# A change to a kernel

A Trainium2 kernel in raw Bass. Each change is traced through the code before it is run; then its result is given, and at the end why.

## The inputs

The reference program's inputs, by name, type and shape:

~~~text
L0_attn_x: float32 [2, 1024, 128]
L0_attn_Wq: float32 [128, 128]
L0_attn_bq: float32 [128]
L0_attn_Wk: float32 [128, 128]
L0_attn_bk: float32 [128]
L0_attn_Wv: float32 [128, 128]
L0_attn_bv: float32 [128]
L0_attn_Wa: float32 [16, 128]
L0_attn_ba: float32 [16]
L0_attn_Wb: float32 [16, 128]
L0_attn_bb: float32 [16]
L0_attn_conv_q: float32 [128, 1, 4]
L0_attn_conv_k: float32 [128, 1, 4]
L0_attn_conv_v: float32 [128, 1, 4]
L0_attn_Wo: float32 [128, 128]
L0_attn_bo: float32 [128]
L0_ffn_w_gate: float32 [352, 128]
L0_ffn_w_up: float32 [352, 128]
L0_ffn_w_down: float32 [128, 352]
L1_attn_Wqkv: float32 [128, 384]
L1_attn_bqkv: float32 [384]
L1_attn_Wproj: float32 [128, 128]
L1_attn_bproj: float32 [128]
L1_ffn_gate_w: float32 [128, 8]
L1_ffn_sh_gate: float32 [128, 256]
L1_ffn_sh_up: float32 [128, 256]
L1_ffn_sh_down: float32 [256, 128]
L1_ffn_rt_gate: float32 [8, 128, 256]
L1_ffn_rt_up: float32 [8, 128, 256]
L1_ffn_rt_down: float32 [8, 256, 128]
~~~

## The kernel

This version passes the check below. Parts that the changes do not touch are left out, as marked.

~~~python
import concourse.bass as bass
from concourse import mybir
from contextlib import ExitStack
F32 = mybir.dt.float32
BF16 = mybir.dt.bfloat16
I32 = mybir.dt.int32
ALU = mybir.AluOpType
ACT = mybir.ActivationFunctionType
AX = mybir.AxisListType
BATCH, SEQ, D = 2, 1024, 128
TOKENS = BATCH * SEQ
P = 128
TILES = TOKENS // P
BANK = 512
# ... lines 15 to 22 left out
SLOTS = TILES + EXPERTS
WIDE_ROW = D + 4
def wait(eng, sem, value):
    if not isinstance(value, int) or value > 0:
        eng.wait_ge(sem, value)
class Chain:
    def __init__(self, eng, sem):
        self.eng, self.sem, self.n = eng, sem, 0
# ... lines 31 to 34 left out
    def link(self, instruction):
        self.mark(instruction)
        self.eng.wait_ge(self.sem, self.n)
# ... lines 38 to 53 left out
    def sb(self, name, shape, dt=F32, ctx=None):
        return (ctx or self.ctx).enter_context(self.nc.sbuf_tensor(name, shape, dt))
    def ps(self, name, shape, dt=F32, ctx=None):
# ... lines 57 to 72 left out
class Norm:
# ... lines 74 to 85 left out
    def on_vector_stats(self, ch):
# ... lines 87 to 92 left out
        nc.vector.scalar_tensor_tensor(tmp[:, 4, :], tmp[:, 3, :], D / 4, tmp[:, 2, :], ALU.mult, ALU.add).then_inc(self.s_var, 1)
    def on_scalar(self, act):
        act.preload_act_table(ACT.Sqrt)
        act.wait_ge(self.s_var, 1)
        self.nc.scalar.activation(self.std[:, :], self.tmp[:, 4, :], ACT.Sqrt, bias=self.k.eps[:, 0:1], scale=1.0 / D).then_inc(self.s_std, 1)
# ... lines 98 to 100 left out
    def on_vector_apply(self, dve, at=0, count=TILES):
        dve.wait_ge(self.s_rstd, 1)
        for t in range(at, at + count):
            self.nc.vector.tensor_scalar(self.xn[:, t, :], self.k.x[:, t, :], self.mean[:, t:t + 1],
                                         self.rstd[:, t:t + 1], ALU.subtract, ALU.mult).then_inc(self.s_xn, 1)
class Quant:
# ... lines 107 to 119 left out
    def on_vector(self, ch, src, slot, s_y):
# ... lines 121 to 127 left out
        nc.vector.scalar_tensor_tensor(self.y[:, slot, :], xs, ONE_BELOW, magic, ALU.mult, ALU.add).then_inc(s_y, 1)
# ... lines 129 to 133 left out
class Prepare:
# ... lines 135 to 190 left out
    def on_scalar(self, act):
# ... lines 192 to 196 left out
        nc.scalar.copy(k.down_wT[0:KT[2][1], 2, :], self.turned[2][0:KT[2][1], 2 * D:3 * D]).then_inc(self.s_ready, 1)
def fp4_ffn(k, tag, a, rows_drams=None, moe=None, delta=None):
    nc = k.nc
    PAIRS = TILES // 2
# ... lines 201 to 203 left out
    with ExitStack() as ctx:
# ... lines 205 to 222 left out
        with nc.Block() as block:
# ... lines 224 to 232 left out
            def _(dve):
                chx, chh = Chain(dve, s_xdve), Chain(dve, s_hdve)
                def quantise_x(g):
                    wait(dve, ln.s_xn, (g + 1) * XTILES)
                    wait(dve, s_xq, g - 1)
                    qx.on_vector(chx, ln.xn[:, g * XTILES:(g + 1) * XTILES, :].rearrange("p t c -> p (t c)"), g % 2, s_xy)
                def quantise_h(j):
# ... lines 240 to 242 left out
                    wait(dve, s_hq, j - 1)
                    qh.on_vector(chh, h[:, :, :].rearrange("p s c -> p (s c)"), j % 2, s_hy)
                def residual(j):
                    dve.wait_ge(s_yd, j + 1)
                    xs = k.x[:, 2 * j:2 * j + 2, :].rearrange("p t c -> p (t c)")
                    nc.vector.scalar_tensor_tensor(xs, y[:, j % 2, 0:2 * D], 0.5, xs, ALU.mult, ALU.add).then_inc(s_res, 1)
# ... lines 249 to 275 left out
            def _(pool):
                def finish_x(g):
# ... lines 278 to 280 left out
                    wait(pool, s_xtp, g - 1)
                    qx.on_gpsimd_scale(xq[:, g % 2, :], g % 2).then_inc(s_xq, 1)
                def finish_h(j):
# ... lines 284 to 286 left out
                    wait(pool, s_tp, j)
# ... lines 288 to 299 left out
            def _(pe):
                def turn_x(g, evicted):
                    pe.wait_ge(s_xq, g + 1)
                    wait(pe, s_hqT, evicted)
                    wait(pe, s_xqT, g - 1)
# ... lines 305 to 307 left out
                def gate_up(j):
                    pe.wait_ge(s_xqT, j // 2 + 1)
                    wait(pe, s_h, j)
# ... lines 311 to 315 left out
                def turn_h(j):
                    pe.wait_ge(s_hq, j + 1)
                    pe.wait_ge(s_xqT, XG if j > 1 else XG - 1)
                    wait(pe, s_hqT, j)
# ... lines 320 to 323 left out
                def project(j):
                    pe.wait_ge(s_hqT, j + 1)
                    wait(pe, s_res, j - 1)
# ... lines 327 to 350 left out
            def _(act):
                def columns(g):
                    act.wait_ge(s_xtp, g + 1)
                    nc.scalar.copy(xqT[:, g * XTILES * P:(g + 1) * XTILES * P], tp[:, g % 2, :]).then_inc(s_xqT, 1)
                def gate(j):
                    act.wait_ge(s_gu, j + 1)
                    wait(act, s_h, j)
                    nc.scalar.activation(silu[:, :, :], gu[:, :, 0, 0:FF], ACT.Silu).then_inc(s_silu, 1)
                def hidden_columns(j):
                    act.wait_ge(s_tp, j + 1)
                    wait(act, s_yd, j)
                    nc.scalar.copy(hqT[:, :, 0:2, :].rearrange("p s t c -> p s (t c)"), tp[:, :, 0:2 * P])
                    nc.scalar.copy(hqT[0:KT[2][1], :, 2, :], tp[0:KT[2][1], :, 2 * P:3 * P]).then_inc(s_hqT, 1)
# ... lines 364 to 378 left out
HEADS = 16
DH = D // HEADS
TAPS = 4
CHUNK = 32
CHUNKS = SEQ // CHUNK
NC = BATCH * CHUNKS
PAIRS = CHUNK // 2
NORM_EPS = 1e-6
class Delta:
# ... lines 388 to 396 left out
        self.bias = k.sb("d_bias", [P, 5], ctx=ctx)
# ... lines 398 to 404 left out
    def on_sync(self, sp, w):
        for m, name in enumerate("qkv"):
            sp.dma_start(self.wT[:, m, :], w[f"w{name}T"]).then_inc(self.s_w, 16)
            sp.dma_start(self.bias[:, m:m + 1], w[f"b{name}"]).then_inc(self.s_w, 16)
            sp.dma_start(self.taps[:, m, :], w[f"conv_{name}"]).then_inc(self.s_w, 16)
        for m, name in enumerate("ab"):
            sp.dma_start(self.gT[:, m, :], w[f"w{name}T"]).then_inc(self.s_w, 16)
            sp.dma_start(self.bias[:, 3 + m:4 + m], w[f"b{name}"]).then_inc(self.s_w, 16)
        sp.dma_start(self.woT[:, :], w["woT"]).then_inc(self.s_w, 16)
        sp.dma_start(self.bo[:, :], w["bo"].to_broadcast([P, P])).then_inc(self.s_w, 16)
    def on_gpsimd(self, pool):
# ... lines 416 to 421 left out
        nc.gpsimd.affine_select(out=heads(self.same_head), in_=heads(self.same_head), compare_op=ALU.is_ge, fill=0.0, base=0,
                                pattern=[[-DH, HEADS], [0, DH]], channel_multiplier=1).then_inc(self.s_mask, 1)
        pool.wait_ge(self.s_mask, 3)
        nc.gpsimd.affine_select(out=heads(self.same_head), in_=heads(self.same_head), compare_op=ALU.is_ge, fill=0.0,
                                base=DH - 1, pattern=[[DH, HEADS], [0, DH]], channel_multiplier=-1).then_inc(self.s_mask, 1)
    def on_vector(self, dve):
# ... lines 428 to 430 left out
        nc.vector.tensor_reduce(self.channel[:, :], k.ident[:, :].rearrange("p (h e) -> p e h", e=DH), AX.X,
                                ALU.add).then_inc(self.s_maskv, 1)
# ... lines 433 to 437 left out
def delta_attention(k, delta):
    with ExitStack() as ctx:
# ... lines 440 to 445 left out
        with ExitStack() as inner:
# ... lines 447 to 451 left out
            first = k.sb("first", [P, PAIRS, DH, NC], ctx=inner)
# ... lines 453 to 458 left out
def delta_front(k, delta, qT, kT, decay, nab, bv):
# ... lines 460 to 462 left out
    NB = TOKENS // BANK
# ... lines 464 to 466 left out
    Q, K, V = 0, 1, 2
# ... lines 468 to 473 left out
    with ExitStack() as ctx:
# ... lines 475 to 495 left out
        with nc.Block() as block:
            @block.gpsimd
            def _(pool):
                nc.gpsimd.memset(pad[:, :, :, 0:LEAD], 0.0)
                nc.gpsimd.memset(pad[:, :, :, LEAD + SEQ:PAD], 0.0).then_inc(s_pad, 1)
# ... lines 501 to 506 left out
                for m in range(2):
                    nc.gpsimd.tensor_copy(gwide[:, m, :].rearrange("p (h d) -> p h d", d=DH),
                                          delta.gT[:, m, :].unsqueeze(2).to_broadcast([P, HEADS, DH])).then_inc(s_g, 1)
            @block.tensor
            def _(pe):
                def turn(g):
                    wait(pe, s_xT, g - 1)
# ... lines 514 to 517 left out
                def project(n):
                    m, c = PROJECTED[n]
                    wait(pe, s_xT, c + 1)
                    wait(pe, s_used, n - 3)
# ... lines 522 to 529 left out
                def value_conv(c):
                    b, o = c // PER_SEQ, c % PER_SEQ * BANK
                    pe.wait_ge(s_used, 2 * NB + PER_SEQ * (b + 1))
                    wait(pe, s_value, c - 1)
# ... lines 534 to 544 left out
                def key_factors(c):
                    pe.wait_ge(s_inv, 1)
                    wait(pe, s_fin, c - 1)
# ... lines 548 to 572 left out
            def _(act):
                def columns(g):
                    act.wait_ge(s_tp, g + 1)
                    nc.scalar.copy(xnT[:, g * BANK:(g + 1) * BANK], tp[:, g % 2, :]).then_inc(s_xT, 1)
                def projected(n):
# ... lines 578 to 580 left out
                    nc.scalar.activation(pad[:, m, b, LEAD + o:LEAD + o + BANK], ps[:, n % 4, :], ACT.Silu,
                                         bias=delta.bias[:, m:m + 1]).then_inc(s_used, 1)
# ... lines 583 to 595 left out
                def query(b):
                    act.wait_ge(s_cvq, b + 1)
                    to = qT[:, :, b * CHUNKS:(b + 1) * CHUNKS].rearrange("p t n -> p n t")
                    nc.scalar.activation(to, by_chunk(conv[:, Q, b, :]), ACT.Silu)
                def gate(n, to, bias):
                    act.wait_ge(s_pj, n + 1)
                    nc.scalar.activation(to, by_chunk(ps[:, n % 4, :]), ACT.Sigmoid, bias=bias).then_inc(s_used, 1)
# ... lines 603 to 631 left out
            def _(dve):
                ch = Chain(dve, s_dve)
                def tap(m, b, j):
                    dst, at = (conv_last[:, :], SEQ - BANK) if m == V else (conv[:, m, b, :], 0)
                    src, by = pad[:, m, b, at + j:SEQ + j], delta.taps[:, m, j:j + 1]
# ... lines 637 to 675 left out
def delta_scan(k, delta, hist, qT, kT, decay, nab, bv, qa, s1):
# ... lines 677 to 680 left out
    with ExitStack() as ctx:
# ... lines 682 to 711 left out
        with nc.Block() as block:
            @block.gpsimd
            def _(pool):
# ... lines 715 to 717 left out
                def decays(kind, p):
                    wait(pool, s_state[kind], p)
                    pool.wait_ge(s_aa, p + 1)
                    nc.gpsimd.tensor_tensor(decayed[:, kind], before(kind, p), spread(aa[:, p, :]), ALU.mult).then_inc(s_dec[kind], 1)
                def add_first(kind, p):
                    pool.wait_ge(s_dec[kind], p + 1)
                    pool.wait_ge(s_o1[kind], p + 1)
                    nc.gpsimd.tensor_tensor(decayed[:, kind], decayed[:, kind], outer1[:, kind], ALU.add).then_inc(s_added[kind], 1)
                nc.gpsimd.memset(start[:, OWN], 0.0).then_inc(s_init, 1)
                nc.gpsimd.tensor_copy(start[:, THROUGH], delta.channel[:, :].unsqueeze(2).to_broadcast([P, DH, NC])).then_inc(s_init, 1)
                def join_own(p):
                    pool.wait_ge(s_added[OWN], p + 1)
                    pool.wait_ge(s_o2[OWN], p + 1)
                    nc.gpsimd.tensor_tensor(hist[:, OWN, p], decayed[:, OWN], outer2_own[:, :, :], ALU.add).then_inc(s_state[OWN], 1)
# ... lines 732 to 745 left out
            def _(act):
                nc.scalar.copy(ga[:, :, 1, :], by_pair(decay[:, :, :])[:, :, 1, :]).then_inc(s_ga, 1)
                for p in range(PAIRS):
                    for kind in (THROUGH, OWN):
                        act.wait_ge(s_w[kind], p + 1)
                        nc.scalar.copy(s1[:, kind, p, :], sums[:, kind, 0, 0, :]).then_inc(s_kept[kind], 1)
# ... lines 752 to 759 left out
            def _(pe):
# ... lines 761 to 766 left out
                def add_rows(kind, p):
                    pe.wait_ge(s_prod[kind], p + 1)
                    wait(pe, s_kept[kind], p)
# ... lines 770 to 795 left out
            def _(dve):
                def product(kind, p):
                    dve.wait_ge(s_key, p + 1)
                    wait(dve, s_state[kind], p)
# ... lines 800 to 802 left out
                def weights(kind, p):
# ... lines 804 to 808 left out
                    if kind == OWN:
                        u = sums[:, kind, 2]
                        nc.vector.tensor_tensor(u, sums[:, kind, 1], bv[:, two, :], ALU.add).then_inc(s_ub, 1)
# ... lines 812 to 815 left out
                    nc.vector.tensor_tensor(wt[:, kind, 2, :], u[:, 1, :], wt[:, kind, 0, :], ALU.add).then_inc(s_w[kind], 1)
                def outers(kind, p):
# ... lines 818 to 821 left out
                    wait(dve, s_state[kind], p)
                    nc.vector.tensor_tensor(halves(second), halves(spread(wt[:, kind, 2, :])), key(p, 1),
                                            ALU.mult).then_inc(s_o2[kind], 1)
                def join_through(p):
                    dve.wait_ge(s_o2[THROUGH], p + 1)
                    dve.wait_ge(s_added[THROUGH], p + 1)
                    nc.vector.tensor_tensor(hist[:, THROUGH, p], decayed[:, THROUGH], outer2[:, THROUGH], ALU.add).then_inc(s_state[THROUGH], 1)
# ... lines 829 to 850 left out
                nc.vector.tensor_scalar(delta.q_norm[:, 1, :], delta.q_norm[:, 0, :], NORM_EPS, None, ALU.add).then_inc(s_qn, 1)
                dve.wait_ge(s_qn, 1)
                nc.vector.reciprocal(delta.q_scale[:, :], delta.q_norm[:, 1, :])
def delta_starts(k, delta, hist, first, qT, qa, nab, bv, decay, s1, qw, z, zT, za, zw):
# ... lines 855 to 858 left out
    with ExitStack() as ctx:
# ... lines 860 to 871 left out
        with nc.Block() as block:
            @block.gpsimd
            def _(pool):
                def first_weights(piece, step):
# ... lines 876 to 882 left out
                    elif step == 2:
                        pool.wait_ge(s_piece, 2 * piece + 1)
                        nc.gpsimd.tensor_tensor(own, own, of_first(bv[:, :, :]), ALU.add).then_inc(s_piece, 1)
# ... lines 886 to 895 left out
                nc.gpsimd.memset(first[:, 0], 0.0).then_inc(s_piece, 1)
# ... lines 897 to 929 left out
            def _(dve):
                def weigh_own(n):
                    p, second = n // 2, n % 2 or n == 2 * LAST
                    state = hist[:, 0, p]
                    to, by = (state, qT[:, 2 * p + 1, :]) if second else (first[:, p + 1], qa[:, p + 1, :])
# ... lines 935 to 947 left out
            def _(act):
                def transition(c):
                    if c >= 4:
                        act.wait_ge(s_chain, BATCH * (c - 3))
                    nc.scalar.copy(*spread(1, c)).then_inc(s_fin[1], 1)
                transition(0)
                transition(1)
                for c in range(CHUNKS):
# ... lines 956 to 960 left out
                    nc.scalar.copy(S[:, c % 2], psS[:, c % 2, 0:BATCH]).then_inc(s_S, 1)
                    if c - CHUNKS // 2 - 3 in EARLY_Z:
                        act.wait_ge(s_z, CHUNKS // 2)
                        nc.scalar.copy(*z_group(z, zT, c - CHUNKS // 2 - 3)).then_inc(s_early, 1)
def z_group(z, zT, c):
    at = slice(c * BANK // CHUNK, (c + 1) * BANK // CHUNK)
    return (zT[:, :, at].rearrange("p t n -> p n t"), z[:, c * BANK:(c + 1) * BANK].rearrange("p (n t) -> p n t", t=CHUNK))
def z_scaled(pool, k, zT, za, zw, decay, w1, c):
    at = slice(c * BANK // CHUNK, (c + 1) * BANK // CHUNK)
    first = lambda ap: ap[:, :, :].rearrange("p (q t) n -> p q t n", t=2)[:, :, 0, at]
# ... lines 971 to 974 left out
def delta_out(k, delta, hist, first, z, kT, decay, w1, qw, zT, za, zw, oT, spare):
    nc = k.nc
    NB = TOKENS // BANK
# ... lines 978 to 983 left out
    with ExitStack() as ctx:
# ... lines 985 to 994 left out
        with nc.Block() as block:
# ... lines 996 to 1002 left out
            def _(pe):
# ... lines 1004 to 1011 left out
                def dots(c):
                    to = z[:, c * BANK:c * BANK + BANK // 2]
                    nc.tensor.matmul(to, delta.same_head[:, :], qw[:, :, columns(c)], start=True, stop=False)
                    nc.tensor.matmul(to, delta.same_head[:, :], zw[:, :, columns(c)], start=False, stop=True).then_inc(s_dots, 1)
# ... lines 1016 to 1042 left out
            def _(dve):
                for n, c in enumerate(ORDER):
# ... lines 1045 to 1048 left out
                    if n >= 2:
                        wait(dve, s_o, n - 1)
# ... lines 1051 to 1053 left out
                    if n >= 1:
                        nc.vector.tensor_tensor(first[:, 1:, :, at], first[:, 1:, :, at], through[:, n % 2], ALU.add)
                        dve.wait_ge(s_weighed, n + 1)
                        nc.vector.tensor_tensor(hist[:, 0, :, :, at], hist[:, 0, :, :, at], late, ALU.add).then_inc(s_ready, 1)
# ... lines 1058 to 1061 left out
                    nc.vector.tensor_tensor(extra[:, n % 2, 0], extra[:, n % 2, 0], za[:, 0, at], ALU.add).then_inc(s_extra, 1)
# ... lines 1063 to 1071 left out
            def _(act):
                for c in LATE_Z:
                    nc.scalar.copy(*z_group(z, zT, c)).then_inc(s_z, 1)
                for n, c in enumerate(ORDER):
                    act.wait_ge(s_o, n + 1)
                    to = oT[:, c * BANK:(c + 1) * BANK].rearrange("p (n q t) -> p t q n", t=2, q=PAIRS)
# ... lines 1078 to 1120 left out
def moe_ffn(k, moe, rows_dram, result_dram, tag, out=None):
    with ExitStack() as ctx:
        which = k.sb(f"which{tag}", [P, SLOTS], I32, ctx=ctx)
        rows = k.sb(f"rows{tag}", [P, SLOTS, WIDE_ROW], ctx=ctx)
# ... lines 1125 to 1131 left out
def moe_front(k, moe, which, rows, rows_dram, s_rows, tag):
    nc = k.nc
    NB = TOKENS // BANK
    GROUP = BANK // P
    ET = [P, EXPERTS, TILES]
    with ExitStack() as ctx:
# ... lines 1138 to 1142 left out
        top, score, first, spot = (f(n, [P, TILES]) for n in ("top", "score", "first", "spot"))
# ... lines 1144 to 1162 left out
        with nc.Block() as block:
# ... lines 1164 to 1178 left out
            def _(pe):
# ... lines 1180 to 1190 left out
                def count():
# ... lines 1192 to 1232 left out
            def _(act):
                ln.on_scalar(act)
                act.preload_act_table(ACT.Sigmoid)
                for g in range(NB):
                    act.wait_ge(s_tp, g + 1)
                    nc.scalar.copy(xnT[:, g * BANK:(g + 1) * BANK], gu[:, g // 2, g % 2, :]).then_inc(s_xT, 1)
# ... lines 1239 to 1246 left out
            def _(dve):
# ... lines 1248 to 1253 left out
                def residual(c):
                    dve.wait_ge(s_y, c + 1)
                    xr = k.x[:, GROUP * c:GROUP * (c + 1), :].rearrange("p t c -> p (t c)")
                    nc.vector.scalar_tensor_tensor(xr, y[:, c % 2, :], 0.5, xr, ALU.mult, ALU.add).then_inc(s_res, 1)
# ... lines 1258 to 1306 left out
def moe_routed(k, moe, which, rows, result_dram, s_rows, tag, out):
    nc = k.nc
    with ExitStack() as ctx:
# ... lines 1310 to 1320 left out
        s_added, s_tx, s_xT, s_gu, s_silu, s_h, s_th, s_hT, s_y, s_res, s_stored, s_out = (k.sem(f"{n}{tag}") for n in names)
        s_back = [k.sem(f"s_back{n}{tag}") for n in range(4)]
        with nc.Block() as block:
            @block.sync
            def _(sp):
# ... lines 1326 to 1329 left out
                if out is not None:
                    for g in range(4):
                        sp.wait_ge(s_added, g + 1)
                        sp.dma_start(out.rearrange("b (t p) c -> p (b t) c", p=P)[:, 4 * g:4 * g + 4, :], k.x[:, 4 * g:4 * g + 4, :]
                                     ).then_inc(s_out, 16)
                    sp.wait_ge(s_out, 4 * 16)
            @block.tensor
            def _(pe):
                def to_columns(j):
# ... lines 1339 to 1341 left out
                    nc.tensor.transpose(tpx[:, j % 2, 0:P], rows[:, j, 0:D], k.ident[:, :]).then_inc(s_tx, 1)
# ... lines 1343 to 1381 left out
            def _(act):
                def columns(j):
# ... lines 1384 to 1386 left out
                    nc.scalar.copy(rowsT[:, j % 2, :], tpx[:, j % 2, 0:P]).then_inc(s_xT, 1)
                def hidden_columns(j):
# ... lines 1389 to 1391 left out
                    nc.scalar.copy(hT[:, j % 2, :], tph[:, j % 2, 0:INNER]).then_inc(s_hT, 1)
# ... lines 1393 to 1403 left out
            def _(dve):
# ... lines 1405 to 1416 left out
                for g in range(4):
                    dve.wait_ge(s_back[g], 16)
                    xr = k.x[:, 4 * g:4 * g + 4, :].rearrange("p t c -> p (t c)")
                    nc.vector.scalar_tensor_tensor(xr, back[:, 4 * g:4 * g + 4, :].rearrange("p t c -> p (t c)"), 0.5, xr,
                                                   ALU.mult, ALU.add).then_inc(s_added, 1)
# ... lines 1422 to 1425 left out
            def _(pool):
                for n in range(ROW_LOADS):
                    pool.wait_ge(s_rows[n], 16)
                for j in range(SLOTS):
                    pool.wait_ge(s_res, j + 1)
                    nc.gpsimd.indirect_dma_start(out=result_dram[:, :],
                                                 out_offset=bass.IndirectOffsetOnAxis(ap=rows[:, j, D:D + 1].bitcast(I32), axis=0),
# ... lines 1433 to 1439 stand in the diff
SCALE = float(DH) ** -0.5
MASKED = -1e30
BIG = 3e38
HALFQ = QT // 2
PLACE = [i if i < HALFQ else QT + HALFQ - 1 - i for i in range(QT)]
def queries_of(j, par):
    spots = sorted(PLACE[i] // 2 for i in range(j, QT) if PLACE[i] % 2 == par)
# ... lines 1447 to 1457 left out
MASKS = [[k for k, (j, par) in enumerate(item) if PLACE[j] % 2 == par] for item in ITEMS]
# ... lines 1459 to 1461 left out
GROUPS = ((0, 1), (1, 2), (2, 4), (4, 8), (8, 12), (12, 16))
EARLY = 3
def pieces_of(u):
    at, out = 0, []
# ... lines 1466 to 1496 left out
def causal_attention(k, w, parts_dram, tag="_c"):
    nc = k.nc
    NB = TOKENS // BANK
    NQK = 2 * NB
    RING = 4
    ring = ring_table()
    with ExitStack() as ctx:
        QA = k.sb("QA", [P, HEADS, SEQ], BF16, ctx=ctx)
        KA = k.sb("KA", [P, HEADS, SEQ], BF16, ctx=ctx)
        V = k.sb("V", [P, BATCH, QT, HEADS, DH + 1], ctx=ctx)
        wqkv = k.sb("c_wqkv", [P, 3 * D], ctx=ctx)
        wp = k.sb("c_wp", [P, D], ctx=ctx)
        bias = k.sb("c_bias", [P, 2], ctx=ctx)
# ... lines 1510 to 1516 left out
        rest = k.sb("qk_rest", [P, RING, BANK], ctx=ctx)
        parts = k.sb("qk_parts", [P, RING, PARTS, BANK], BF16, ctx=ctx)
# ... lines 1519 to 1524 left out
        ones = k.sb("c_ones", [PARTS, SEQ], BF16, ctx=ctx)
# ... lines 1526 to 1529 left out
        YT = k.sb("YT", [P, BATCH, SEQ], ctx=ctx)
        den = k.sb("c_den", [P, 2 * P], ctx=ctx)
        rec = k.sb("c_rec", [P, 2 * P], ctx=ctx)
        bank = k.ps("c_bank", [P, 8, BANK], ctx=ctx)
        ln = Norm(k, tag, ctx)
        O, tm = bank[:, 6, :], bank[:, 7, :].bitcast(BF16)
        (s_w, s_ldve, s_t, s_xT, s_qk, s_hi, s_rest, s_mid, s_lo, s_v, s_vcopy, s_set, s_fill, s_bias, s_ones, s_fresh) = (
            k.sem(n) for n in ("s_cw", "s_cldve", "s_ct", "s_cxT", "s_qk", "s_hi", "s_rest", "s_mid", "s_lo", "s_v",
                               "s_vcopy", "s_cset", "s_cfill", "s_cbias", "s_cones", "s_cfresh"))
        s_out = [k.sem(f"s_parts{r}") for r in range(RING)]
        s_gat = [k.sem(f"s_gather{g}") for g in range(len(GROUPS))]
        (s_mx, s_nm, s_neg, s_split, s_ms, s_tm, s_tme, s_row, s_st, s_pt, s_mk, s_av, s_ot, s_den, s_rec, s_bc, s_yn,
         s_y) = (
            k.sem(n) for n in ("s_mx", "s_nm", "s_neg", "s_split", "s_ms", "s_tm", "s_tme", "s_row", "s_st", "s_pt",
                               "s_mk", "s_av", "s_ot", "s_den", "s_crec", "s_bc", "s_yn", "s_cy"))
        s_yt = [k.sem("s_yt0"), k.sem("s_yt1")]
        s_sum = k.sem("s_csum")
        NOUT = 8
        def slot_of(x):
            return bank[:, 2 * ring[x][0]:2 * ring[x][0] + 2, :]
        def free_slot(eng, x):
# ... lines 1551 to 1556 stand in the diff
                sp.dma_start(wqkv[:, :], w["wqkv"]).then_inc(s_w, 16)
                for m in range(2):
                    sp.dma_start(bias[:, m:m + 1], w["bqkv"][m * D:(m + 1) * D].rearrange("(p a) -> p a", a=1)).then_inc(s_w, 16)
                sp.dma_start(wide[:, 0, :], w["bqkv"][2 * D:].rearrange("(a n) -> a n", a=1).to_broadcast([P, D])).then_inc(s_w, 16)
                sp.dma_start(wide[:, 1, :], w["bproj"].rearrange("(a n) -> a n", a=1).to_broadcast([P, D])).then_inc(s_w, 16)
                sp.dma_start(wp[:, :], w["wproj"]).then_inc(s_w, 16)
                sp.wait_ge(s_ones, 1)
                for b in range(BATCH):
                    o = HALFP * b + MAXROW
                    sp.dma_start(KA[o:o + PARTS, :, :], ones[:, :].unsqueeze(1).to_broadcast([PARTS, HEADS, SEQ])).then_inc(s_fill, 16)
# ... lines 1567 to 1587 stand in the diff
                        o = HALFP * b + MAXROW
                        sp.dma_start(QA[o:o + PARTS, h, :], nrows[b * PARTS * QT:(b + 1) * PARTS * QT, :]).then_inc(s_row, 16)
                def send_out(h):
                    sp.wait_ge(s_ot, h + 1)
                    for par in range(2):
                        for b in range(BATCH):
                            g = 2 * par + b
                            dst = YT[h * DH:(h + 1) * DH, b, :].rearrange("p (n two c) -> p two n c", two=2, c=P)[:, par]
                            sp.dma_start(dst, OT[32 * g:32 * g + DH, h % 2, :].rearrange("p (n c) -> p n c", c=P)).then_inc(s_yt[h % 2], 16)
                            sp.dma_start(den[h * DH + 2 * g:h * DH + 2 * g + 2, :], OT[32 * g + DH:32 * g + DH + 1, h % 2, :]
                                         ).then_inc(s_yt[h % 2], 16)
                rows = outs = 0
                for u in range(-1, HEADS * NST + 1):
# ... lines 1601 to 1607 stand in the diff
                        outs += 1
            @block.gpsimd
            def _(pool):
                nc.gpsimd.memset(ones[:, :], 1.0).then_inc(s_ones, 1)
                nc.gpsimd.memset(zeros[:, :], 0.0).then_inc(s_set, 1)
                nc.gpsimd.memset(zb[:, :], 0.0).then_inc(s_set, 1)
                nc.gpsimd.memset(fresh[:, :, :], -BIG).then_inc(s_fresh, 1)
                pool.wait_ge(s_fresh, 1)
                for p in range(HALFQ):
                    first = (2 * HALFQ + 1) * p
                    nc.gpsimd.memset(fresh[:, :, first], BIG).then_inc(s_fresh, 1)
                    nc.gpsimd.memset(fresh[:, :, first + p + 1], BIG).then_inc(s_fresh, 1)
                nc.gpsimd.memset(V[:, :, :, :, DH:DH + 1].rearrange("p b j h a -> p (b j h a)"), 1.0).then_inc(s_set, 1)
                nc.gpsimd.tensor_copy(sel[:, :, :, :], k.ident[:, :].rearrange("p (h s) -> p s h", s=DH).unsqueeze(3).to_broadcast(
                    [P, DH, HEADS, DH])).then_inc(s_set, 1)
                pool.wait_ge(s_set, 4)
                for n, base in enumerate((0, HALFP, -HALFP)):
# ... lines 1625 to 1629 left out
                for n, t in enumerate((idm, future)):
                    for half, s, shift in ((0, 0, 0), (0, 1, 1), (1, 0, 2), (1, 1, 0)):
                        at = slice(HALFP * half, HALFP * (half + 1))
                        nc.gpsimd.tensor_copy(t[at, s, :], shifted[at, 3 * n + shift, :]).then_inc(s_set, 1)
                def add_bias():
                    pool.wait_ge(s_w, 6 * 16)
                    pool.wait_ge(ln.s_xn, TILES)
                    nc.gpsimd.tensor_tensor(k.x[:, :, :], k.x[:, :, :], wide[:, 1, :].unsqueeze(1).to_broadcast([P, TILES, D]),
                                            ALU.add).then_inc(s_bias, 1)
                def split(h):
                    pool.wait_ge(s_neg, h + 1)
                    wait(pool, s_tm, h - 1)
# ... lines 1642 to 1647 left out
                    nc.gpsimd.tensor_tensor(q[:, :, 0, :], nm, z, ALU.add).then_inc(s_split, 1)
                    pool.wait_ge(s_split, 4 * h + 2)
                    nc.gpsimd.tensor_tensor(lf, nm, q[:, :, 0, :], ALU.subtract).then_inc(s_split, 1)
                    pool.wait_ge(s_split, 4 * h + 3)
                    nc.gpsimd.tensor_tensor(q[:, :, 1, :], lf, z, ALU.add).then_inc(s_split, 1)
                    pool.wait_ge(s_split, 4 * h + 4)
                    nc.gpsimd.tensor_tensor(q[:, :, 2, :], lf, q[:, :, 1, :], ALU.subtract).then_inc(s_ms, 1)
                def causal(u):
                    _, pieces = pieces_of(u)
                    starts = [pieces[m][3] + P * (PLACE[pieces[m][0]] // 2 - pieces[m][2]) for m in MASKS[u % NST]]
                    if starts:
                        pool.wait_ge(s_pt, u + 1)
                        for n, at in enumerate(starts):
# ... lines 1661 to 1664 left out
                rows = 0
                for u in range(-1, HEADS * NST):
                    while rows < (HEADS if u >= ENDED else maxima_due(u) // NMX):
                        split(rows)
                        if rows == 0:
                            add_bias()
                        rows += 1
                    if u >= 0:
                        causal(u)
            @block.vector
            def _(dve):
                ln.on_vector_stats(Chain(dve, s_ldve))
                ln.on_vector_rstd(dve)
# ... lines 1678 to 1684 stand in the diff
                    dve.wait_ge(s_hi, n + 1)
# ... lines 1686 to 1692 stand in the diff
                dve.wait_ge(s_set, 3)
                for g in range(4):
                    dve.wait_ge(s_v, g + 1)
                    b, j0 = g * 4 // QT, g * 4 % QT
                    nc.vector.tensor_tensor(V[:, b, j0:j0 + 4, :, 0:DH], bank[:, g, :].rearrange("p (j h d) -> p j h d", j=4, d=DH),
                                            wide[:, 0, :].rearrange("p (h d) -> p h d", d=DH).unsqueeze(1).to_broadcast([P, 4, HEADS, DH]),
                                            ALU.add).then_inc(s_vcopy, 1)
                dve.wait_ge(s_fresh, 1 + 2 * HALFQ)
                for m in range(HEADS * NMX):
                    h, n = m // NMX, m % NMX
                    if n == 0:
                        wait(dve, s_neg, h - 1)
# ... lines 1705 to 1707 left out
                    if n == NMX - 1:
                        dve.wait_ge(s_nm, m + 1)
                        wait(dve, s_ms, h - 1)
                        nc.vector.tensor_tensor_scan(runmax[:, h % 2].rearrange("p b n -> p (b n)"), fresh[:, :, :].rearrange("p b n -> p (b n)"),
                                                     blockmax[:, h % 2].rearrange("p b n -> p (b n)"), 0.0, ALU.max, ALU.min).then_inc(s_neg, 1)
                for r in range(2):
                    dve.wait_ge(s_yt[r], 16 * NOUT * HEADS // 2)
                nc.vector.reciprocal(rec[:, :], den[:, :]).then_inc(s_rec, 1)
                for b in range(BATCH):
                    for par in range(2):
# ... lines 1718 to 1720 left out
                        nc.vector.tensor_tensor(y, y, bank[:, g, :].rearrange("p (n c) -> p n c", c=P), ALU.mult).then_inc(s_yn, 1)
                dve.wait_ge(s_bias, 1)
                for g in range(4):
                    dve.wait_ge(s_y, g + 1)
                    xr = k.x[:, 4 * g:4 * g + 4, :].rearrange("p t c -> p (t c)")
                    nc.vector.tensor_tensor(xr, xr, bank[:, 4 + g, :], ALU.add).then_inc(s_sum, 1)
                    dve.wait_ge(s_sum, g + 1)
                    k.tile_stats(4 * g, 4)
            @block.scalar
            def _(act):
                def columns(c):
                    act.wait_ge(s_t, c + 1)
# ... lines 1733 to 1739 stand in the diff
                for n in range(NQK):
                    m, r = n % 2, n % RING
# ... lines 1742 to 1753 stand in the diff
                    nc.scalar.copy(nrows[:, :], tm[0:BATCH * PARTS * QT, 0:P]).then_inc(s_tme, 1)
                def copy_out(h):
                    act.wait_ge(s_av, (h + 1) * len(VALUES))
                    wait(act, s_yt[h % 2], 16 * NOUT * (h // 2))
                    nc.scalar.copy(OT[:, h % 2, :], O).then_inc(s_ot, 1)
                rows = outs = 0
                for u in range(-1, HEADS * NST + 1):
                    if 0 <= u < HEADS * NST:
# ... lines 1762 to 1765 left out
                    while rows < rows_due(u):
                        rows_out(rows)
                        rows += 1
# ... lines 1769 to 1772 left out
            def _(pe):
                def turn_tiles(c):
                    for t in range(4 * c, 4 * c + 4):
                        pe.wait_ge(ln.s_xn, t + 1)
                        o = PLACE[t % QT] % HALFQ * P
                        ins = nc.tensor.transpose(bank[:, c, o:o + P], ln.xn[:, t, :], k.ident[:, :])
                    ins.then_inc(s_t, 1)
                def project(c):
                    pe.wait_ge(s_xT, c + 1)
                    for m in range(2):
                        n = 2 * c + m
                        wait(pe, s_rest, n - RING + 1)
                        nc.tensor.matmul(bank[:, 4 + n % RING, :], wqkv[:, m * D:(m + 1) * D], xnT[:, c * BANK:(c + 1) * BANK],
                                         start=True, stop=True).then_inc(s_qk, 1)
                keep_busy(k, bank[:, 7, :], 4)
# ... lines 1788 to 1793 left out
                for t in range(TILES):
                    o = (t // QT * QT + PLACE[t % QT]) * P
                    ins = nc.tensor.matmul(bank[:, t // 4, (t % 4) * D:(t % 4 + 1) * D], xnT[:, o:o + P], wqkv[:, 2 * D:],
                                           start=True, stop=True)
                    if t % 4 == 3:
                        ins.then_inc(s_v, 1)
                pe.wait_ge(s_vcopy, 4)
                pe.wait_ge(s_rest, NQK)
                pe.wait_ge(s_set, 18)
                def group_of(h):
                    return next(g for g, (h0, h1) in enumerate(GROUPS) if h0 <= h < h1)
                def max_item(m):
                    h, blocks = m // NMX, BLOCKS[HALFQ * (m % NMX):HALFQ * (m % NMX + 1)]
                    if m % NMX == 0:
                        pe.wait_ge(s_gat[group_of(h)], 16 * 2 * BATCH)
                    free_slot(pe, (1, m))
                    out = slot_of((1, m))
                    starts = [n for n in range(HALFQ) if n == 0 or blocks[n] != (blocks[n - 1][0], blocks[n - 1][1] + 1)]
                    for n, end in zip(starts, starts[1:] + [HALFQ]):
                        i, spot = blocks[n]
                        for b in range(BATCH):
                            at = slice(HALFP * b, HALFP * b + MAXROW)
                            ins = nc.tensor.matmul(out[:, b, n * P:end * P], QA[at, h, PLACE[i] * P:(PLACE[i] + 1) * P],
                                                   KA[at, h, spot * P:(spot + end - n) * P], start=True, stop=True, skip_group_check=True)
                    for n, (i, spot) in enumerate(blocks):
                        if spot == PLACE[i]:
                            for s in range(2):
                                for b in range(BATCH):
                                    at = slice(HALFP * b, HALFP * (b + 1))
# ... lines 1823 to 1825 left out
                def max_to_rows(h):
                    pe.wait_ge(s_ms, h + 1)
                    wait(pe, s_tme, h)
                    nc.tensor.transpose(tm[0:BATCH * PARTS * QT, 0:P], nparts[:, h % 2].rearrange("p b s i -> p (b s i)"),
                                        shifted[:, 0, :]).then_inc(s_tm, 1)
                def score_item(u):
# ... lines 1832 to 1838 left out
                    for j, par, f, o, n in pieces:
                        for b in range(BATCH):
                            at = slice(HALFP * b, HALFP * b + MAXROW + PARTS)
                            q = QA[at, h, :].rearrange("p (n two c) -> p two n c", two=2, c=P)[:, par, f:f + n // P, :]
                            ins = nc.tensor.matmul(out[:, b, o:o + n], KA[at, h, PLACE[j] * P:(PLACE[j] + 1) * P], q, start=True, stop=True)
                    ins.then_inc(s_st, 1)
                def value_group(a):
# ... lines 1846 to 1849 left out
                    if items[0] == 0:
                        wait(pe, s_ot, h)
# ... lines 1852 to 1859 left out
                for u in range(-1, HEADS * NST):
# ... lines 1861 to 1865 left out
                    while rows < rows_due(u):
                        max_to_rows(rows)
                        rows += 1
# ... lines 1869 to 1871 left out
                keep_busy(k, bank[:, 4, :], 9)
                pe.wait_ge(s_rec, 1)
                for b in range(BATCH):
                    for par in range(2):
                        g = 2 * par + b
                        for half in range(2):
                            ins = nc.tensor.matmul(bank[:, g, half * 2 * P:(half + 1) * 2 * P], sel[:, 2 * g + half].rearrange("p h d -> p (h d)"),
                                                   rec[:, :], start=True, stop=True)
                        ins.then_inc(s_bc, 1)
                pe.wait_ge(s_ot, HEADS)
                for t in range(TILES):
                    if t % QT == 0:
                        pe.wait_ge(s_yn, 2 * (t // QT + 1))
                    o = PLACE[t % QT] * P
                    ins = nc.tensor.matmul(bank[:, 4 + t // 4, (t % 4) * D:(t % 4 + 1) * D], YT[:, t // QT, o:o + P],
                                           wp[:, :], start=True, stop=True)
                    if t % 4 == 3:
                        ins.then_inc(s_y, 1)
def build_program(nc, a, out):
    with ExitStack() as ctx:
# ... lines 1892 to 1898 stand in the diff
            k.in_stage(fp4_ffn, "_f1", a, rows_drams, None, delta)
            k.in_stage(delta_attention, delta)
        moe = Moe(k, ctx)
        k.in_stage(fp4_ffn, "_f2", a, None, moe)
        k.in_stage(moe_ffn, moe, rows_drams[0], result_dram, "_m1")
        k.in_stage(causal_attention, a, parts_dram)
        k.in_stage(moe_ffn, moe, rows_drams[1], result_dram, "_m2", out)
def kernel(**inputs):
    import numpy as np
    import concourse.bacc as bacc
    from concourse.bass_utils import run_bass_kernel_spmd
    d0 = {n[len("L0_attn_"):]: np.asarray(v) for n, v in inputs.items() if n.startswith("L0_attn_")}
    arrays = {"x": d0["x"], "woT": d0["Wo"].T, "bo": d0["bo"].reshape(1, D)}
    for n in "qkv":
        arrays[f"w{n}T"] = d0[f"W{n}"].T
        arrays[f"b{n}"] = d0[f"b{n}"].reshape(D, 1)
        arrays[f"conv_{n}"] = d0[f"conv_{n}"].reshape(D, TAPS)
    for n in "ab":
        arrays[f"w{n}T"] = d0[f"W{n}"].T
# ... lines 1918 to 1925 stand in the diff
    nc = bacc.Bacc("TRN2", target_bir_lowering=False, num_devices=1)
    aps = {n: nc.dram_tensor(f"in_{n}", v.shape, mybir.dt.from_np(v.dtype), kind="ExternalInput").ap()
           for n, v in arrays.items()}
    out = nc.dram_tensor("out", (BATCH, SEQ, D), F32, kind="ExternalOutput").ap()
    build_program(nc, aps, out)
    r = run_bass_kernel_spmd(nc, [{f"in_{n}": v for n, v in arrays.items()}], core_ids=[0])
    return r.results[0]["out"]
~~~

## The check

Each version is built for the chip and then run in the instruction-level simulator with its race detector on. The run must end, and the outputs must be finite and agree with the reference within bounds. A version can fail by a data race, a semaphore race, a deadlock, NaN or inf, wrong values, a read of memory that it has not written, or a refusal by the build. The simulator fills memory that was never written with NaN and refuses most reads of bytes that still belong to an earlier tile. The race detector takes semaphore waits and drains, with what follows from them, as order. Queue order serves between TensorE's matmuls and transposes, except in the row-tile case below; on another engine it does not order a compute instruction's write after an earlier compute instruction's read, whatever the distance. It also counts as data races, when nothing orders them, two engines on one PSUM bank and 32-partition quadrant, reads included; two matmuls from different row tiles of one tiling mode into one bank and quadrant; and two Pool instructions in which different Q7 cores both read or both write the same 16 partitions, the cores being counted from each operand's start partition. A wait on an engine's compute instruction covers its earlier compute instructions. Most reads of SBUF or PSUM bytes last written under another tensor's name are refused, padding included.

## Change 1, to the kernel above

~~~diff
--- before.py
+++ after.py
@@ -1433,7 +1433,9 @@
                                                  in_=results[:, j, :], in_offset=None).then_inc(s_stored, 16)
 QT = SEQ // P
 PARTS = 3
-COPIES = (((0, 0, 3), (3, 0, 2), (5, 0, 1)), ((3, 0, 3), (0, 1, 1), (1, 0, 0)))
+SLOT = ((1, 0, 2), (0, 2, 1))
+STORED = (((0, 2), (1, 3)), ((0, 3), (0, 1)))
+GATHERED = (((0, 2), (0, 4)), ((2, 4), (0, 4)))
 PRODUCTS = 6
 MAXROW = PRODUCTS * DH
 HALFP = P // BATCH
@@ -1551,6 +1553,17 @@
             before = ring[x][1]
             if before is not None:
                 eng.wait_ge((s_pt, s_nm)[before[0]], before[1] + 1)
+        def all_stored(eng):
+            for r in range(RING):
+                eng.wait_ge(s_out[r], 16 * len(STORED[r % 2]) * NQK // RING)
+        def gather(eng, g, m):
+            h0, h1 = GROUPS[g]
+            for b in range(BATCH):
+                o, at = HALFP * b, slice(b * SEQ, (b + 1) * SEQ)
+                for first, end in GATHERED[m]:
+                    eng.dma_start((QA, KA)[m][o:o + (end - first) * DH, h0:h1, :],
+                                  parts_dram[m, first:end].rearrange("s (d h) t -> (s d) h t", h=HEADS)[:, h0:h1, at]).then_inc(s_gat[g], 16)
+                    o += (end - first) * DH
         with nc.Block() as block:
             @block.sync
             def _(sp):
@@ -1567,21 +1580,14 @@
                 for n in range(NQK):
                     c, m = n // 2, n % 2
                     sp.wait_ge(s_lo, n + 1)
-                    for s0, part, count in COPIES[m]:
-                        src = parts[:, n % RING, part:part + count, :] if count else parts[:, n % RING, part:part + 1, :].to_broadcast([P, 2, BANK])
-                        sp.dma_start(parts_dram[m, :, :, s0:s0 + (count or 2), c * BANK:(c + 1) * BANK].rearrange("h d s t -> (h d) s t"),
-                                     src).then_inc(s_out[n % RING], 16)
-                for r in range(RING):
-                    sp.wait_ge(s_out[r], 16 * len(COPIES[r % 2]) * NQK // RING)
-                def gather(g):
-                    h0, h1 = GROUPS[g]
-                    for b in range(BATCH):
-                        o, at = HALFP * b, slice(b * SEQ, (b + 1) * SEQ)
-                        for m, dst in enumerate((QA, KA)):
-                            sp.dma_start(dst[o:o + MAXROW, h0:h1, :], parts_dram[m, h0:h1, :, :, at].rearrange("h d s t -> (d s) h t")
-                                         ).then_inc(s_gat[g], 16)
+                    to = 0
+                    for first, end in STORED[m]:
+                        sp.dma_start(parts_dram[m, to:to + end - first, :, c * BANK:(c + 1) * BANK].rearrange("s p t -> p s t"),
+                                     parts[:, n % RING, first:end, :]).then_inc(s_out[n % RING], 16)
+                        to += end - first
+                all_stored(sp)
                 for g in range(EARLY):
-                    gather(g)
+                    gather(sp, g, 1)
                 def send_rows(h):
                     sp.wait_ge(s_tme, h + 1)
                     for b in range(BATCH):
@@ -1601,7 +1607,8 @@
                     while rows < rows_due(u):
                         send_rows(rows)
                         if EARLY + rows < len(GROUPS):
-                            gather(EARLY + rows)
+                            gather(sp, EARLY + rows, 0)
+                            gather(sp, EARLY + rows, 1)
                         rows += 1
                     while outs < outs_due(u):
                         send_out(outs)
@@ -1678,7 +1685,8 @@
                 ln.on_vector_apply(dve)
                 def low(n):
                     dve.wait_ge(s_mid, n + 1)
-                    nc.vector.tensor_tensor(parts[:, n % RING, 2, :], rest[:, n % RING, :], parts[:, n % RING, 1, :],
+                    hi, mid, lo = SLOT[n % 2]
+                    nc.vector.tensor_tensor(parts[:, n % RING, lo, :], rest[:, n % RING, :], parts[:, n % RING, mid, :],
                                             ALU.subtract).then_inc(s_lo, 1)
                 for n in range(NQK):
                     m = n % 2
@@ -1686,7 +1694,7 @@
                     if n >= RING:
                         dve.wait_ge(s_lo, n - RING + 1)
                     nc.vector.scalar_tensor_tensor(rest[:, n % RING, :], bank[:, 4 + n % RING, :], bias[:, m:m + 1],
-                                                   parts[:, n % RING, 0, :], ALU.add, ALU.subtract).then_inc(s_rest, 1)
+                                                   parts[:, n % RING, SLOT[m][0], :], ALU.add, ALU.subtract).then_inc(s_rest, 1)
                     if n >= 1:
                         low(n - 1)
                 low(NQK - 1)
@@ -1733,7 +1741,7 @@
                     nc.scalar.copy(xnT[:, c * BANK:(c + 1) * BANK], bank[:, c, :]).then_inc(s_xT, 1)
                 def middle(n):
                     act.wait_ge(s_rest, n + 1)
-                    nc.scalar.copy(parts[:, n % RING, 1, :], rest[:, n % RING, :]).then_inc(s_mid, 1)
+                    nc.scalar.copy(parts[:, n % RING, SLOT[n % 2][1], :], rest[:, n % RING, :]).then_inc(s_mid, 1)
                 ln.on_scalar(act)
                 act.wait_ge(s_w, 6 * 16)
                 columns(0)
@@ -1742,12 +1750,15 @@
                     if m == 0 and n // 2 + 1 < NB:
                         columns(n // 2 + 1)
                     act.wait_ge(s_qk, n + 1)
-                    wait(act, s_out[r], 16 * len(COPIES[m]) * (n // RING))
-                    nc.scalar.activation(parts[:, r, 0, :], bank[:, 4 + r, :], ACT.Identity, bias=bias[:, m:m + 1]).then_inc(s_hi, 1)
+                    wait(act, s_out[r], 16 * len(STORED[m]) * (n // RING))
+                    nc.scalar.activation(parts[:, r, SLOT[m][0], :], bank[:, 4 + r, :], ACT.Identity, bias=bias[:, m:m + 1]).then_inc(s_hi, 1)
                     if n >= 1:
                         middle(n - 1)
                 middle(NQK - 1)
                 act.preload_act_table(ACT.Exp)
+                all_stored(act)
+                for g in range(EARLY):
+                    gather(act, g, 0)
                 def rows_out(h):
                     act.wait_ge(s_tm, h + 1)
                     wait(act, s_row, 16 * BATCH * h)
@@ -1892,7 +1903,7 @@
         k = Kernel(nc, ctx)
         rows_drams = [nc.dram_tensor(f"sorted_rows{n}", (SLOTS * P, WIDE_ROW), F32, kind="Internal").ap() for n in range(2)]
         result_dram = nc.dram_tensor("routed_results", (TOKENS + SLOTS * P, D), F32, kind="Internal").ap()
-        parts_dram = nc.dram_tensor("qk_parts_dram", (2, HEADS, DH, PRODUCTS, TOKENS), BF16, kind="Internal").ap()
+        parts_dram = nc.dram_tensor("qk_parts_dram", (2, 4, D, TOKENS), BF16, kind="Internal").ap()
         k.ffn_weights(ctx)
         with ExitStack() as early:
             delta = Delta(k, early)
@@ -1918,8 +1929,12 @@
         arrays[f"b{n}"] = np.repeat(d0[f"b{n}"], DH).reshape(D, 1)
     for n in ("w_gate", "w_up", "w_down"):
         arrays[n] = inputs[f"L0_ffn_{n}"]
-    for n in ("Wqkv", "bqkv", "Wproj", "bproj"):
+    for n in ("Wproj", "bproj"):
         arrays[n.lower()] = inputs[f"L1_attn_{n}"]
+    for n in ("Wqkv", "bqkv"):
+        w = np.asarray(inputs[f"L1_attn_{n}"])
+        by_head = w[..., :2 * D].reshape(w.shape[:-1] + (2, HEADS, DH))
+        arrays[n.lower()] = np.concatenate([np.swapaxes(by_head, -1, -2).reshape(w.shape[:-1] + (2 * D,)), w[..., 2 * D:]], axis=-1)
     for n in ("gate_w", "sh_gate", "sh_up", "sh_down", "rt_gate", "rt_up", "rt_down"):
         arrays[n] = inputs[f"L1_ffn_{n}"]
     arrays = {n: np.ascontiguousarray(v) for n, v in arrays.items()}
~~~

### Trace

1. The hunks in order.
 - Hunk 1: `COPIES` goes; `SLOT`, `STORED` and `GATHERED` arrive.
 - Hunk 2: `all_stored(eng)` and `gather(eng, g, m)` are defined. They use `s_out`, `s_gat`, `QA`, `KA` and `parts_dram`.
 - Hunk 3: the sync stores now follow `STORED`, and the sync queue gathers only m = 1 for the EARLY groups.
 - Hunk 4: the later groups gather m = 0 and m = 1, both on sync.
 - Hunks 5 and 6: Vector's slots in `parts` follow `SLOT`.
 - Hunks 7 and 8: Scalar's slots and its `s_out` wait change. Scalar also waits for all stores and gathers m = 0 for groups 0 to 2.
 - Hunk 9: `parts_dram` becomes (2, 4, D, TOKENS).
 - Hunk 10: the host permutes the Q and K columns of `Wqkv` and `bqkv`.

2. Do the six products survive? The old Q rows by s were hi, mid, lo, hi, mid, hi, and the old K rows were mid, hi, hi, hi, mid, lo. The pairs were hi·mid, mid·hi, lo·hi, hi·hi, mid·mid, hi·lo. In the new code `SLOT[0] = (1, 0, 2)` lays Q out as [mid, hi, lo]. `STORED[0]` takes 0:2 and 1:3, so DRAM holds mid, hi, hi, lo. `SLOT[1] = (0, 2, 1)` lays K out as [hi, lo, mid], and 0:3 then 0:1 give hi, lo, mid, hi. `GATHERED[0]` yields mid, hi, mid, hi, hi, lo. `GATHERED[1]` yields mid, hi, hi, lo, mid, hi. The pairs are mid·mid, hi·hi, mid·hi, hi·lo, hi·mid, lo·hi: the same six, so the sum is right.

3. Do the rows name the right head and channel? The host reshapes 2*D columns to (2, 16, 8), swaps the last two axes, and so puts channel p at d*16 + h. The gather's `"s (d h) t -> (s d) h t"` with h = HEADS reads that order. The stride of d is 16*TOKENS, and eight of them make 128*TOKENS, the stride of s, so (s d) is one regular axis. The bias is one-dimensional, its prefix shape is (), and it gets the same permutation. V's columns are kept. Values agree here.

4. Shapes. A store's destination is [128, n, 512] after the rearrange, and its source `parts[:, n % RING, first:end, :]` is [128, n, 512], with n = 2, 2 for Q and 3, 1 for K. `to` ends at 4 for both, which matches the second dimension of `parts_dram`. A gather writes 16 partitions then 32 from o = 64b, ending at 64b + 48 = 64b + MAXROW. The ones and the maxima rows start there, so nothing overlaps. All are plain DMAs with equal bf16 dtypes, issued from SP or ACT, which is legal.

5. The store semaphore. Each n adds two DMAs, 32, to `s_out[n % 4]`. Each r serves two values of n, so the total is 64. `all_stored` waits for 16 * 2 * 8 // 4 = 64, the full total. Scalar at n = 4 waits for 32, which only n = 0's stores can supply: n = 4's stores follow `s_lo` 5, which follows that very activation. Both queues may therefore read `parts_dram` safely.

6. Slots on Scalar and Vector. n = 0 writes hi to slot 1; the subtract reads `SLOT[m][0]` = 1; `middle(0)` writes slot 0; `low(0)` reads 0 and writes 2. n = 1 uses 0, 2, 1 in the same roles. n = 7 has m = 1 and ring slot 3, which is consistent. All three slots are written before `s_lo` releases the store. No unwritten byte is stored.

7. Could Scalar's new `all_stored(act)` block for ever? It follows `middle(NQK - 1)`, which releases Vector's last `low`, which gives `s_lo` 8, which lets SP issue the last stores. None of these needs Scalar again. The wait ends.

8. Now the gather semaphore. Before, `gather(g)` issued one DMA for each of 2 batches and 2 operands: 4 DMAs, 64. Now one call `gather(eng, g, m)` issues 2 batches times two entries of `GATHERED[m]`: 4 DMAs, 64. Each group gets two calls, m = 0 and m = 1, so `s_gat[g]` receives 8 increments of 16, 128 in all. What does the consumer wait for? `max_item` is printed: `pe.wait_ge(s_gat[group_of(h)], 16 * 2 * BATCH)`, which is 64. No hunk touches that line.

9. First trip: h = 0, group 0. SP issues four K DMAs on `s_gat[0]`; ACT issues four Q DMAs on the same semaphore after its own `all_stored`. Nothing orders the two queues. PE passes at 64, which the four K DMAs alone can supply, or the four Q DMAs, or a mix of single engine increments. The matmul then reads `QA[at, h, ...]` and `KA[at, h, ...]`, both over 48 rows. The DMA page of the Trainium skill warns of just this: completions are not in issue order, and a count shared by DMAs in flight can be filled by a later one's increments while an earlier one's data is missing.

10. A middle group: g = 3, heads 4 to 7. SP issues m = 0, then m = 1, on one queue, all 8 DMAs on `s_gat[3]`. A wait at 64 might look like "Q has landed", but K would be missing even then, and the queue gives no completion order. The last group, g = 5, is the same. Could another wait on `s_gat` close it? The only printed one is this. Lines left out in `max_item` come after its first reads, and those in `score_item` come later still, since the scores need the maxima.

11. How does this show? The wait for 64 can be met by different increments out of 128, and the remaining increments are unordered with it; that is a fault of the semaphore itself, on every schedule. Right after it, the matmul's reads of `QA` and `KA` are unordered with the DMA writes, a data race. If a part has not landed, the bytes are unwritten. The wait comes before the reads.

12. Weighing. Layout, products, shapes and `s_out` hold. The one fault is the doubled number of increments on `s_gat` against the unchanged 64. It is certain, and the ambiguous wait is met before the matmul that uses the data, so a semaphore race is forecast first, with the data race on `QA` or `KA` the nearest alternative.

Verdict before the run: it fails with a semaphore race (chance of passing: 3 in 100).

### Result

The version failed with a semaphore race.

~~~text
SemaphoreRace: PE (I-8025) waits for semaphore $130 s_gather0 >= 64, which can be met by SP (I-6227) (incremented it to 16), Activation (I-7419) (incremented it to 32), SP (I-6228) (incremented it to 48), Activation (I-7420) (incremented it to 64) and also by Activation (I-7420) (incremented it to 64), SP (I-6229) (incremented it to 80), Activation (I-7421) (incremented it to 96), SP (I-6230) (incremented it to 112): on hardware the wait may pass after either.
~~~

## Trying a fix

Steps 8 and 9 found this fault. The message's `s_gather0 >= 64` is `s_gat[0]` in `max_item`, and its increments from SP and Activation, listed up to 112, are the K and Q gathers sharing it. A repair has to make the wait count all eight DMAs, 128.

~~~diff
--- before.py
+++ after.py
@@ -1817,5 +1817,5 @@
                     h, blocks = m // NMX, BLOCKS[HALFQ * (m % NMX):HALFQ * (m % NMX + 1)]
                     if m % NMX == 0:
-                        pe.wait_ge(s_gat[group_of(h)], 16 * 2 * BATCH)
+                        pe.wait_ge(s_gat[group_of(h)], 16 * sum(len(G) for G in GATHERED) * BATCH)
                     free_slot(pe, (1, m))
                     out = slot_of((1, m))
~~~

The sum over `GATHERED` is 4, so the wait becomes 16 * 4 * 2 = 128, the full total of every group, and no other increment can stand in for a missing one. Groups 3 to 5 also issue eight DMAs each, so the wait ends. The remaining risk is a second fault that the first one hid, in the order of the stores and gathers through `parts_dram` or in the new layout; steps 2 to 7 give no sign of one. Chance of passing: 90 in 100.

The patched version passed the check.

The run confirms that a wait for 128 closes the race on `s_gather0`, and that the rest of the change passes the check beside it; the patched version was not run on a chip. The patch cures the fault. It adds no order beyond need, since the first matmul of `max_item` reads both `QA` and `KA`, and gives up no part of the change. Separate semaphores for Q and K, each waited for at 64, would also do, so a single wait for 128 is not the only repair.

## Why change 1 failed

The rule is the DMA page's of the Trainium skill: only the full count says that all data has landed, and DMAs in flight that share a semaphore can fill a smaller count. Before the change `16 * 2 * BATCH` was a group's full total, which protected the reads. A chip would be harmed: the matmul could read `QA` or `KA` rows before they arrive.

The trace in hindsight. Steps 8 and 9 decided it, and step 9's mix of both queues is what the message lists. Step 11 is sound on the semaphore fault, which the run reported. The data race on `QA` and `KA` that it also names follows from the code, but no run reported that pair; the patched version's full count closes it. The pass also shows that the layout, the six products, the host permutation, the `s_out` totals and the new `all_stored(act)` wait, taken together, satisfy the check.

To carry over. When a DMA is split into several or moved to a second queue, recount all increments on its semaphore and compare the total with each consumer's wait, including waits that the diff does not touch. A wait below the total is sound only where every increment that it does not count is ordered after the wait or after the increments that it counts, as with Scalar's wait for 32 of the 64 on `s_out` in step 5.
